# A change to a kernel

A Trainium2 kernel in raw Bass. Each change is traced through the code before it is run; then its result is given, and at the end why.

## The inputs

From the reference program:

~~~python
kernel_name = 'mk_seq_preln_d1_jaxref_r4_237fb2'
~~~

The reference program's inputs, by name, type and shape:

~~~text
L0_attn_x: float32 [4, 1024, 256]
L0_attn_wq: float32 [256, 1024]
L0_attn_wk_down: float32 [256, 64]
L0_attn_wv_down: float32 [256, 64]
L0_attn_wk_up: float32 [32, 128]
L0_attn_wv_up: float32 [32, 128]
L0_attn_wo: float32 [1024, 256]
L0_ffn_attn_mask: bool [1024, 1024]
L0_ffn_Wg: float32 [256, 16]
L0_ffn_Wq: float32 [16, 256, 64]
L0_ffn_bq: float32 [16, 64]
L0_ffn_Wkv: float32 [16, 256, 128]
L0_ffn_bkv: float32 [16, 128]
L0_ffn_Wo: float32 [16, 64, 256]
L0_ffn_bo: float32 [256]
L0_ffn_ln_g: float32 [256]
L0_ffn_ln_b: float32 [256]
~~~

## The kernel

This version passes the check below. Parts that the changes do not touch are left out, as marked.

~~~python
from contextlib import ExitStack
import concourse.bass as bass
from concourse import mybir
B, T, D = 4, 1024, 256
NH, NKV, DH, DL = 8, 2, 128, 32
HG = NH // NKV
P = 128
TT = T // P
CH = 512
NC = T // CH
CT = CH // P
ND = D // P
KS = 3 * DL
KM = KS + 2
EPS = 1e-5
# ... lines 16 to 31 left out
def mx_units():
    out = []
    for t in range(TT):
        w = (t % CT + 1) * P
        per = HG if HG * w <= 2 * CH else 2
        out += [(t, h, per, 1, w) for h in range(0, HG, per)]
        if t >= CT:
            out += [(t, h, 2, 0, CH) for h in range(0, HG, 2)]
    return out
MX = mx_units()
NMX = len(MX)
MX_C0 = sum(u[0] < CT for u in MX)
# ... lines 44 to 54 stand in the diff
    return [[u for u in uses if u not in names] for uses in window]
USES_AT = {
    FIRST: [without(WINDOW0, "sum1", "sT1", "rT1", "f2", "f3"), WINDOW1],
    MID: [WINDOW0, WINDOW1],
    LAST: [without(WINDOW0, "xT0", "xT1", "xT2", "xT3", "k0", "k1", "qa0", "qa1", "v"),
# ... lines 60 to 65 stand in the diff
    ACT, ALU, AX = mybir.ActivationFunctionType, mybir.AluOpType, mybir.AxisListType
    with ExitStack() as ctx:
        def sb(name, shape, dtype=F):
            return ctx.enter_context(nc.sbuf_tensor(name, shape, dtype))
        def ps(name, shape, dtype=F):
            return ctx.enter_context(nc.psum_tensor(name, shape, dtype))
        def sem(name):
            return ctx.enter_context(nc.semaphore(name))
        ident = sb("ident", [P, P])
# ... lines 75 to 81 stand in the diff
        wkd = sb("wkd", [P, ND, NKV * DL])
        wvd = sb("wvd", [P, ND, NKV * DL])
        wvo = sb("wvo", [P, NKV, D])
        upT = sb("upT", [P, 2, DL])
        up = sb("up", [DL, 2, DH])
        x = sb("x", [P, B, TT, D])
        xn = sb("xn", [P, TT, D])
        xnT = sb("xnT", [P, ND, T])
        q_hi = sb("q_hi", [P, T], R)
        q_lo = sb("q_lo", [P, T], R)
        k_hi = sb("k_hi", [NKV * DL, T], R)
        k_lo = sb("k_lo", [NKV * DL, T], R)
        v_both = sb("v_both", [P, TT, NKV * DL])
        qs = [sb(f"qs{g}", [KM, NC, HG, CH], R) for g in range(NKV)]
        ks = [sb(f"ks{g}", [KM, T], R) for g in range(NKV)]
        v = [sb(f"v{g}", [P, TT, DL]) for g in range(NKV)]
        pr = sb("pr", [P, 8, HG, CH])
        u_raw = sb("u_raw", [P, CH])
        s_raw = sb("s_raw", [P, CH])
        r_q = sb("r_q", [P, CT, HG])
        r_wide = sb("r_wide", [P, CT, HG, DL])
        uT = [sb(f"uT{g}", [P, T]) for g in range(NKV)]
        mx_part = sb("mx_part", [P, NC, 2, HG, CT])
# ... lines 105 to 133 stand in the diff
        mx_free = sem("mx_free")
        mx_step = sem("mx_step")
        max_ready = sem("max_ready")
        rows_in = sem("rows_in")
        st_full = sem("st_full")
        exp_done = sem("exp_done")
        diag_done = sem("diag_done")
        pair_done = sem("pair_done")
        pv_done = sem("pv_done")
        u_read = sem("u_read")
        wide_ready = sem("wide_ready")
        u_ready = sem("u_ready")
# ... lines 146 to 151 stand in the diff
        xn_ready = sem("xn_ready")
        x1_ready = sem("x1_ready")
        x1b_ready = sem("x1b_ready")
        y_ready = sem("y_ready")
        out_done = sem("out_done")
        carrier = sem("carrier")
        def flat(table):
            return [name for e in range(NE) for name in table[e]]
        def wait_apart(eng, *waits):
            for s, v in waits:
                eng.wait_ge(s, v)
                eng.sem_inc(carrier, 1)
        PV_AHEAD, PAIRS_AHEAD, U_AHEAD, Y_AHEAD = 3, 2, 1, 1
        def pv_count(w, tiles):
            return w * NE + (PV_AHEAD + tiles)
        def pair_count(w, pairs):
            return w * (NE // 2) + (PAIRS_AHEAD + pairs)
        def u_count(w, chunks):
            return w * NC + (U_AHEAD + chunks)
        def y_count(b, chunks):
            return b * NC + (Y_AHEAD + chunks)
        def uses_of(kind):
# ... lines 174 to 181 stand in the diff
        USES_ALL = uses_before(B - 1) + uses_of(LAST)
        def sum0_before(b, g, kind):
            if g:
                return use_no(b, 0, kind, "sum0")
            names = flat(USES_AT[MID][1])
            return uses_before(b) - (len(names) - names.index("sum0"))
# ... lines 188 to 204 stand in the diff
                    sp.dma_start(qs[g][piece * DL:(piece + 1) * DL, c, :, :].bitcast(F), src[:, s].bitcast(F)
                                 ).then_inc(qstack_in[g][c], 16)
            def stack_k(g, c):
                s = slice(c * CH, (c + 1) * CH)
# ... lines 209 to 229 stand in the diff
                if kind != FIRST:
                    put(b - 1, 1)
                wait_apart(sp, (st_full, w * NST + ST_END[7]),
                           (sh_read, use_no(b, 0, kind, "k0") + 1))
                stack_k(0, 0)
                wait_apart(sp, (sh_read, use_no(b, 0, kind, "qa0") + 1))
                stack_q(0, 0)
                wait_apart(sp, (st_full, w * NST + NST),
                           (sh_read, use_no(b, 0, kind, "k1") + 1))
                stack_k(0, 1)
                wait_apart(sp, (sh_read, use_no(b, 0, kind, "qa1") + 1))
                stack_q(0, 1)
                wait_apart(sp, (st_full, w * NST + (NST + ST_END[3])),
                           (sh_read, use_no(b, 1, kind, "qb0") + 1))
                stack_q(1, 0)
                wait_apart(sp, (st_full, w * NST + (NST + ST_END[7])))
                stack_k(1, 0)
                put(b, 0)
                wait_apart(sp, (st_full, w * NST + 2 * NST))
                stack_k(1, 1)
                wait_apart(sp, (sh_read, use_no(b, 1, kind, "qb1") + 1))
                stack_q(1, 1)
            def put(b, c):
                wait_apart(sp, (y_ready, y_count(b, c + 1)))
                sp.dma_start(out_d.rearrange("b (c t p) d -> b c p t d", c=NC, p=P)[b, c], y[:, :, :]
                             ).then_inc(out_done, 16)
            batch(0, FIRST)
            with sp.Fori(1, B - 1) as b:
                batch(b, MID)
            put(B - 2, 1)
            put(B - 1, 0)
            put(B - 1, 1)
            sp.wait_ge(out_done, 16 * y_count(B, 0))
# ... lines 263 to 270 stand in the diff
                off = first_query(c, kt)
                width = CH - off
                if n == 0 or ST[n - 1][0] != e:
                    if kt == 0:
                        pe.wait_ge(rows_in, w * 64 + 32 * (c + 1))
                if not (isinstance(w, int) and w == 0 and n < 2):
                    pe.wait_ge(exp_done, w * NST + (n - 1))
                nc.tensor.matmul(st_ps[n % 2][:, 0:nh * width], ks[g][0:KM, kt * P:(kt + 1) * P],
                                 qs[g][0:KM, c, h0:h0 + nh, off:CH], start=True, stop=True).then_inc(st_full, 1)
            def mx(w, bb, g, n):
                t, h0, nh, own, width = MX[n]
                if n == 0:
                    pe.wait_ge(qstack_in[g][0], (bb + 1) * 16 * 3)
                    pe.wait_ge(kstack_in[g][0], (bb + 1) * 16 * 3)
                if n == MX_C0:
                    pe.wait_ge(qstack_in[g][1], (bb + 1) * 16 * 3)
                    pe.wait_ge(kstack_in[g][1], (bb + 1) * 16 * 3)
# ... lines 288 to 290 left out
                k0 = (t // CT) * CH if own else 0
                bank = mx_ps[n % 2]
                for i in range(nh):
                    last = nc.tensor.matmul(bank[:, i * pitch:i * pitch + width],
                                            qs[g][0:KS, t // CT, h0 + i, t % CT * P:(t % CT + 1) * P],
                                            ks[g][0:KS, k0:k0 + width], start=True, stop=not own)
                    if own:
                        last = nc.tensor.matmul(bank[:, i * pitch + width - P:i * pitch + width],
                                                identb[:, :], maskb[:, :], start=False, stop=True)
                last.then_inc(mx_full, 1)
            def pv(w, g, e):
# ... lines 302 to 306 left out
                if kt == 0 and not (isinstance(w, int) and w == 0 and c == 0):
                    pe.wait_ge(u_read, u_count(w, c))
                if kt >= CT * c:
                    pe.wait_ge(diag_done, w * TT + (kt + 1))
                else:
                    pe.wait_ge(exp_done, w * NST + ST_END[e])
                for h in range(HG):
                    last = nc.tensor.matmul(u_ps[h * DL:(h + 1) * DL, off:CH], v[g][:, kt, :],
                                            pr[:, slot, h, off:CH], start=kt == 0, stop=kt == CT * (c + 1) - 1)
# ... lines 316 to 321 stand in the diff
                    for h in range(HG):
                        last = nc.tensor.matmul(sh_ps[h * DL:(h + 1) * DL, off:CH], ones[:, :],
# ... lines 324 to 369 stand in the diff
                        pe.wait_ge(u_ready, u_count(w, 1))
                    if c == 2:
                        pe.wait_ge(u_ready, u_count(w - 1, 2))
# ... lines 373 to 413 stand in the diff
                mx(0, 0, 0, i)
            def batch(b, kind):
                for g in range(NKV):
                    w = b * 2 + g
                    wn = b * 2 + (g + 1)
                    no_m = kind == LAST and g == 1
# ... lines 420 to 444 left out
            for i, name in enumerate(USES_END):
                fill(name, USES_ALL + i, 2 * B, 0, 0)
        @block.scalar
        def _(act):
            def exps(w, e, sum_before, between=None):
                c, kt = TILES[e]
                off = first_query(c, kt)
                width = CH - off
                slot = e // 2 if e % 2 == 0 else 6 + (e // 2) % 2
# ... lines 454 to 460 stand in the diff
                n0 = ST_END[e - 1] if e else 0
                for n in range(n0, ST_END[e]):
# ... lines 463 to 466 left out
                    nc.scalar.activation(pr[:, slot, h0:h0 + nh, off:CH],
                                         st_ps[n % 2][:, 0:nh * width].rearrange("p (h q) -> p h q", h=nh),
                                         ACT.Exp, scale=SCALE).then_inc(exp_done, 1)
            def copy_u(w, c):
                act.wait_ge(pv_done, pv_count(w, CT if c == 0 else NE))
                if not (isinstance(w, int) and w == 0 and c == 0):
# ... lines 473 to 534 stand in the diff
                    w = b * 2 + g
                    no_before = kind == FIRST and g == 0
                    sums = [None if no_before else sum0_before(b, g, kind),
                            None if no_before else use_no(b, g, kind, "sum1")]
# ... lines 539 to 551 left out
                        exps(b * 2 + 1, 0, use_no(b, 0, kind, "sum0"))
                    elif kind != LAST:
                        exps(b * 2 + 2, 0, use_no(b, 1, kind, "sum0"))
# ... lines 555 to 561 left out
        def _(dve):
            def maxima(w, n):
                t, h0, nh, own, width = MX[n]
                pitch = 2 * CH // nh if width * nh > CH else width
                dve.wait_ge(mx_full, w * NMX + (n + 1))
                nc.vector.tensor_reduce(mx_part[:, t // CT, own, h0:h0 + nh, t % CT],
                                        mx_ps[n % 2][:, 0:nh * pitch].rearrange("p (h k) -> p h k", h=nh)[:, :, 0:width],
# ... lines 569 to 575 stand in the diff
                                            ).then_inc(mx_step, 1)
                    dve.wait_ge(mx_step, w * 3 + 2)
                    m = mx_all[:, :, :]
                nc.vector.tensor_scalar(mx_split[:, 0, :, :], m, -1.0, None, ALU.mult).then_inc(mx_step, 1)
                dve.wait_ge(mx_step, w * 3 + (3 if c else 1))
# ... lines 581 to 619 stand in the diff
                wait_apart(dve, (sh_read, n + 1))
                for t in range(2 * j, 2 * j + 2):
                    last = nc.vector.bn_stats(st2[:, t % CT, :], x[:, b, t, :])
                if j % 2:
                    last.then_inc(ln_step, 1)
            def norm2_stats(steps):
                wait_apart(dve, (ln_step, steps + 1))
                for t in range(CT):
                    last = nc.vector.bn_aggr(mv2[:, t, :], st2[:, t, :])
                last.then_inc(ln_step, 1)
                dve.wait_ge(ln_step, steps + 2)
                nc.vector.tensor_scalar(var2[:, :], mv2[:, :, 1], 1.0 + EPS, EPS * EPS, ALU.mult, ALU.add
                                        ).then_inc(var_ready, 1)
            def norm2_apply(b, c, powers, steps):
                dve.wait_ge(out_done, y_count(b, c) * 16)
                for t in range(CT):
                    last = nc.vector.scalar_tensor_tensor(out=y[:, t, :], in0=x[:, b, c * CT + t, :], scalar=mv2[:, t, 0:1],
                                                          in1=lng[:, :], op0=ALU.subtract, op1=ALU.mult)
                last.then_inc(ln_step, 1)
                dve.wait_ge(ln_step, steps + 3)
                dve.wait_ge(rstd_ready, powers)
                dve.wait_ge(x1b_ready, b * NC + (c + 1))
                for t in range(CT):
                    last = nc.vector.scalar_tensor_tensor(out=y[:, t, :], in0=y[:, t, :], scalar=rstd2[:, t:t + 1],
                                                          in1=x1b[:, t, :], op0=ALU.mult, op1=ALU.add)
                last.then_inc(y_ready, 1)
            def low(name, n, nb):
# ... lines 647 to 661 stand in the diff
                nc.vector.memset(ks[g][KS:KM, :].bitcast(F), 1.0)
# ... lines 663 to 682 stand in the diff
                if name[0] in "kq":
                    low(name, n, b + 1)
                if name[:2] == "sT":
                    reciprocals(n)
                if name == "rT0":
                    divide(w, g, 0, n)
                if name == "rT1":
                    divide(w - 1, 1 - g, 1, n)
# ... lines 691 to 697 stand in the diff
                    no_m = kind == LAST and g == 1
                    for e in range(NE):
# ... lines 700 to 721 stand in the diff
                            norm2_apply(b - 1 if g == 0 else b, 1 - g, powers + 1, steps)
                            steps, powers = steps + 3, powers + 1
                return steps, powers
            batch(0, FIRST)
            with dve.Fori(1, B - 1) as b:
                batch(b, MID)
            steps, powers = batch(B - 1, LAST)
# ... lines 729 to 735 left out
        def _(pool):
            pool.sem_inc(pair_done, PAIRS_AHEAD)
            pool.sem_inc(y_ready, Y_AHEAD)
            pool.sem_inc(out_done, 16 * Y_AHEAD)
            nc.gpsimd.memset(ident[:, :], 0.0).then_inc(const_step, 1)
# ... lines 741 to 747 left out
            nc.gpsimd.tensor_copy(identb[:, :], ident[:, :]).then_inc(consts_ready, 1)
            def rsqrt(out, in_, n, count):
                pool.wait_ge(var_ready, count)
                nc.gpsimd.tensor_tensor(out, in_, minus_half[:, 0:n], ALU.pow).then_inc(rstd_ready, 1)
            def diagonal(w, e):
# ... lines 753 to 757 left out
                nc.gpsimd.affine_select(out=blk, in_=blk, compare_op=ALU.is_ge, fill=0.0, base=0,
                                        pattern=[[0, HG], [1, P]], channel_multiplier=-1).then_inc(diag_done, 1)
            def pair(w, e):
# ... lines 761 to 763 left out
                if kt >= CT * c:
                    pool.wait_ge(diag_done, w * TT + (kt + 1))
                else:
                    pool.wait_ge(exp_done, w * NST + ST_END[e])
                even = pr[:, e // 2, :, off:CH]
                nc.gpsimd.tensor_tensor(even, even, pr[:, 6 + (e // 2) % 2, :, off:CH], ALU.add).then_inc(pair_done, 1)
            def take_v(g):
                nc.gpsimd.tensor_copy(v[g][:, :, :], v_both[:, :, g * DL:(g + 1) * DL]).then_inc(v_ready, 1)
            def add_bias(b, c, reads):
                pool.wait_ge(sh_read, reads)
                pool.wait_ge(y_ready, y_count(b, c))
# ... lines 775 to 794 stand in the diff
                        if e % 2:
                            pair(w, e)
                        for name in USES_AT[kind][g][e]:
                            if name in ("f1", "f3"):
                                cc = int(name[1]) // 2
                                rsqrt(rstd2[:, :], var2[:, :], CT, powers + 1)
                                powers = powers + 1
                                add_bias(b - cc, cc, use_no(b, g, kind, name) + 1)
# ... lines 803 to 812 left out
            powers = batch(B - 1, LAST)
# ... lines 814 to 833 left out
~~~

## The check

Each version is built for the chip and then run in the instruction-level simulator with its race detector on. The run must end, and the outputs must be finite and agree with the reference within bounds. A version can fail by a data race, a semaphore race, a deadlock, NaN or inf, wrong values, a read of memory that it has not written, or a refusal by the build. The simulator fills memory that was never written with NaN and refuses most reads of bytes that still belong to an earlier tile. The race detector takes semaphore waits and drains, with what follows from them, as order. Queue order serves between TensorE's matmuls and transposes, except in the row-tile case below; on another engine it does not order a compute instruction's write after an earlier compute instruction's read, whatever the distance. It also counts as data races, when nothing orders them, two engines on one PSUM bank and 32-partition quadrant, reads included; two matmuls from different row tiles of one tiling mode into one bank and quadrant; and two Pool instructions in which different Q7 cores both read or both write the same 16 partitions, the cores being counted from each operand's start partition. A wait on an engine's compute instruction covers its earlier compute instructions. Most reads of SBUF or PSUM bytes last written under another tensor's name are refused, padding included.

## Change 1, to the kernel above

~~~diff
--- before.py
+++ after.py
@@ -44,11 +44,12 @@
 MX_AT = [1, 1, 1, 1, 1, 1, 2, 2, 2, 2, 3, 3]
 MX_FROM = [sum(MX_AT[:e]) for e in range(NE)]
 assert sum(MX_AT) == NMX and NMX % 2 == 0 and NST % 2 == 0 and NE == 12
-USES_START = ["wqT0", "wqT1", "wqT2", "wqT3", "upT", "wq", "wo", "xT0", "xT1", "k0", "qa0", "xT2", "xT3",
-              "k1", "qa1", "v", "qb0", "qb1", "m0"]
+USES_START = ["wqT0", "wqT1", "wqT2", "wqT3", "upT", "wq", "xT0", "xT1", "k0", "qa0", "xT2", "xT3",
+              "k1", "qa1", "wo", "v", "qb0", "qb1", "m0"]
+SETUP = USES_START.index("xT0")
 FIRST, MID, LAST = 0, 1, 2
-WINDOW0 = [[], ["m1", "sum1"], ["sT1"], ["rT1", "xT0"], ["f2", "xT1"], ["f3", "m0"], ["sum0", "xT2"],
-           ["sT0", "xT3"], ["rT0", "k0"], ["qa0", "k1"], ["v"], ["qa1"]]
+WINDOW0 = [[], ["m1", "sum1"], ["xT0", "sT1"], ["xT1", "rT1"], ["xT2", "f2"], ["f3", "m0"], ["xT3", "sum0"],
+           ["k0", "sT0"], ["qa0", "rT0"], ["k1"], ["qa1"], ["v"]]
 WINDOW1 = [[], ["m1", "sum1"], ["sT1"], ["rT1", "qb0"], ["qb1"], ["m0"], ["sum0"],
            ["sT0"], ["rT0"], ["f0"], ["f1"], []]
 def without(window, *names):
@@ -60,6 +61,7 @@
            without(WINDOW1, "qb0", "qb1", "m0")],
 }
 USES_END = ["sum1", "sT1", "rT1", "f2", "f3"]
+ADD_AT = {9: 6, 11: 8}
 APPLY_AT = [8, 11]
 def program(nc, x_d, wq_d, wkd_d, wvd_d, wku_d, wvu_d, wo_d, lng_d, lnb_d, out_d):
     F, R, BF = mybir.dt.float32, mybir.dt.float32r, mybir.dt.bfloat16
@@ -75,7 +77,7 @@
         identb = sb("identb", [P, P], BF)
         maskb = sb("maskb", [P, P], BF)
         ones = sb("ones", [P, DL])
-        minus_half = sb("minus_half", [P, TT])
+        minus_half = sb("minus_half", [P, B * TT])
         lng = sb("lng", [P, D])
         lnb = sb("lnb", [P, D])
         wqk = sb("wqk", [P, ND, NH * DL])
@@ -105,29 +107,33 @@
         mx_all = sb("mx_all", [P, HG, CT])
         mx_split = sb("mx_split", [P, 2, HG, CT], R)
         mx_row = sb("mx_row", [2 * HG * CT, P], R)
-        st1 = sb("st1", [P, TT, 6])
-        mv1 = sb("mv1", [P, TT, 2])
-        var1 = sb("var1", [P, TT])
-        rstd1 = sb("rstd1", [P, TT])
+        st1 = sb("st1", [P, B, TT, 6])
+        mv1 = sb("mv1", [P, B, TT, 2])
+        var1 = sb("var1", [P, B, TT])
+        rstd1 = sb("rstd1", [P, B, TT])
         st2 = sb("st2", [P, CT, 6])
         mv2 = sb("mv2", [P, CT, 2])
         var2 = sb("var2", [P, CT])
         rstd2 = sb("rstd2", [P, CT])
         x1b = sb("x1b", [P, CT, D])
         y = sb("y", [P, CT, D])
-        wq_in = pr[:, 0, :, :].rearrange("p a b -> p (a b)").rearrange("p (c n) -> p c n", c=ND)
+        wq_in_sb = pr[:, 0, :, :].rearrange("p a b -> p (a b)").rearrange("p (c n) -> p c n", c=ND)
         wo_in = pr[:, 1, :, :].rearrange("p a b -> p (a b)").rearrange("p (h n) -> p h n", h=NH)
         wqT = pr[:, 2, :, :].rearrange("p a b -> p (a b)").rearrange("p (h n) -> p h n", h=NH)
         mx_ps = [ps(f"mx_ps{i}", [P, 2 * CH]) for i in range(2)]
         st_ps = [ps(f"st_ps{i}", [P, CH]) for i in range(2)]
         u_ps = ps("u_ps", [P, CH])
         sh_ps = ps("sh_ps", [P, CH])
+        start_ps = [sh_ps, st_ps[0], st_ps[1], u_ps]
         weights_in = sem("weights_in")
+        wq_in = sem("wq_in")
+        wo_sem = sem("wo_sem")
         x0_in = sem("x0_in")
         x_in = sem("x_in")
         const_step = sem("const_step")
         consts_ready = sem("consts_ready")
         sh_full = sem("sh_full")
+        start_read = [sem(f"start_read{i}") for i in range(4)]
         sh_read = sem("sh_read")
         hi_ready = sem("hi_ready")
         mx_full = sem("mx_full")
@@ -146,6 +152,7 @@
         v_ready = sem("v_ready")
         qstack_in = [[sem(f"qstack_in{g}{c}") for c in range(NC)] for g in range(NKV)]
         kstack_in = [[sem(f"kstack_in{g}{c}") for c in range(NC)] for g in range(NKV)]
+        quad_done = sem("quad_done")
         ln_step = sem("ln_step")
         var_ready = sem("var_ready")
         rstd_ready = sem("rstd_ready")
@@ -174,8 +181,18 @@
             return sum(len(flat(USES_AT[kind][g])) for g in range(NKV))
         def uses_before(b):
             if isinstance(b, int) and b == 0:
-                return len(USES_START)
-            return (b - 1) * uses_of(MID) + (len(USES_START) + uses_of(FIRST))
+                return 0
+            return (b - 1) * uses_of(MID) + uses_of(FIRST)
+        def start_bank(name):
+            return start_ps[USES_START.index(name) % len(start_ps)]
+        def start_sem(name):
+            return start_read[USES_START.index(name) % len(start_ps)]
+        def start_full(name):
+            return USES_START.index(name) + 1
+        def wait_start(eng, name):
+            eng.wait_ge(start_sem(name), USES_START.index(name) // len(start_ps) + 1)
+        def sh_fills(n):
+            return n + (len(USES_START) + 1)
         def use_no(b, g, kind, name):
             before = len(flat(USES_AT[kind][0])) if g else 0
             return uses_before(b) + (before + flat(USES_AT[kind][g]).index(name))
@@ -188,17 +205,17 @@
         block = ctx.enter_context(nc.Block())
         @block.sync
         def _(sp):
-            sp.dma_start(x[:, 0, :, :], x_d[0].rearrange("(t p) d -> p t d", p=P)).then_inc(x0_in, 16)
-            sp.dma_start(wq_in, wq_d.rearrange("(c p) n -> p c n", p=P)).then_inc(weights_in, 16)
             sp.dma_start(up[:, 0, :], wku_d).then_inc(weights_in, 16)
             sp.dma_start(up[:, 1, :], wvu_d).then_inc(weights_in, 16)
+            sp.dma_start(wq_in_sb, wq_d.rearrange("(c p) n -> p c n", p=P)).then_inc(wq_in, 16)
+            sp.dma_start(x[:, 0, :, :], x_d[0].rearrange("(t p) d -> p t d", p=P)).then_inc(x0_in, 16)
             sp.dma_start(wkd[:, :, :], wkd_d.rearrange("(c p) n -> p c n", p=P)).then_inc(weights_in, 16)
             sp.dma_start(wvd[:, :, :], wvd_d.rearrange("(c p) n -> p c n", p=P)).then_inc(weights_in, 16)
-            sp.dma_start(wo_in, wo_d.rearrange("(h p) n -> p h n", p=P)).then_inc(weights_in, 16)
+            sp.dma_start(wo_in, wo_d.rearrange("(h p) n -> p h n", p=P)).then_inc(wo_sem, 16)
+            for b in range(1, B):
+                sp.dma_start(x[:, b, :, :], x_d[b].rearrange("(t p) d -> p t d", p=P)).then_inc(x_in, 16)
             sp.dma_start(lng[:, :], lng_d[None, :].to_broadcast([P, D])).then_inc(weights_in, 16)
             sp.dma_start(lnb[:, :], lnb_d[None, :].to_broadcast([P, D])).then_inc(weights_in, 16)
-            for b in range(1, B):
-                sp.dma_start(x[:, b, :, :], x_d[b].rearrange("(t p) d -> p t d", p=P)).then_inc(x_in, 16)
             def stack_q(g, c):
                 s = slice(c * CH, (c + 1) * CH)
                 for piece, src in enumerate((q_hi, q_hi, q_lo)):
@@ -209,21 +226,19 @@
                 for piece, src in enumerate((k_hi, k_lo, k_hi)):
                     sp.dma_start(ks[g][piece * DL:(piece + 1) * DL, s].bitcast(F),
                                  src[g * DL:(g + 1) * DL, s].bitcast(F)).then_inc(kstack_in[g][c], 16)
-            def after_use(name):
-                sp.wait_ge(sh_read, USES_START.index(name) + 1)
-            after_use("k0")
+            wait_start(sp, "k0")
             stack_k(0, 0)
-            after_use("qa0")
+            wait_start(sp, "qa0")
             stack_q(0, 0)
-            after_use("k1")
+            wait_start(sp, "k1")
             stack_k(0, 1)
-            after_use("qa1")
+            wait_start(sp, "qa1")
             stack_q(0, 1)
             stack_k(1, 0)
             stack_k(1, 1)
-            after_use("qb0")
+            wait_start(sp, "qb0")
             stack_q(1, 0)
-            after_use("qb1")
+            wait_start(sp, "qb1")
             stack_q(1, 1)
             def batch(b, kind):
                 w = b * 2
@@ -263,8 +278,14 @@
         @block.tensor
         def _(pe):
             def shared(n):
-                if not (isinstance(n, int) and n == 0):
+                if isinstance(n, int) and n == 0:
+                    wait_start(pe, USES_START[(len(USES_START) - 1) // 4 * 4])
+                else:
                     pe.wait_ge(sh_read, n)
+            def starting(name):
+                i = USES_START.index(name)
+                if i >= len(start_ps):
+                    wait_start(pe, USES_START[i - len(start_ps)])
             def st(w, g, n):
                 e, h0, nh = ST[n]
                 c, kt = TILES[e]
@@ -316,6 +337,9 @@
                 last.then_inc(pv_done, 1)
             def sums(w, c):
                 pairs = [e for e in range(0, NE, 2) if TILES[e][0] == c]
+                if c:
+                    pairs = [pairs[0], pairs[-1]]
+                    pe.wait_ge(quad_done, w + 1)
                 for e in pairs:
                     off = first_query(*TILES[e])
                     pe.wait_ge(pair_done, pair_count(w, e // 2 + 1))
@@ -324,46 +348,57 @@
                                                 pr[:, e // 2, h, off:CH], start=e == pairs[0], stop=e == pairs[-1])
                 return last
             def fill(name, n, w, wn, nb):
-                shared(n)
+                bank = sh_ps
+                if n is None:
+                    starting(name)
+                    bank = start_bank(name)
+                else:
+                    shared(n)
                 c = int(name[-1]) if name[-1].isdigit() else 0
                 kind = name.rstrip("0123456789")
                 if kind == "xT":
-                    pe.wait_ge(xn_ready, nb + 1)
+                    pe.wait_ge(xn_ready, nb * TT + (1 if n is None else 2 * c - 5))
                     for i in range(2):
                         for d in range(ND):
                             j = 2 * i + d
-                            last = nc.tensor.transpose(sh_ps[:, j * P:(j + 1) * P],
+                            last = nc.tensor.transpose(bank[:, j * P:(j + 1) * P],
                                                        xn[:, 2 * c + i, d * P:(d + 1) * P], ident[:, :])
                 elif kind == "k":
+                    if n is None:
+                        pe.wait_ge(weights_in, 4 * 16)
+                        wait_start(pe, f"xT{2 * c}")
+                        wait_start(pe, f"xT{2 * c + 1}")
                     for d in range(ND):
-                        last = nc.tensor.matmul(sh_ps[0:NKV * DL, :], wkd[:, d, :],
+                        last = nc.tensor.matmul(bank[0:NKV * DL, :], wkd[:, d, :],
                                                 xnT[:, d, c * CH:(c + 1) * CH], start=d == 0, stop=d == ND - 1)
                 elif kind in ("qa", "qb"):
+                    if n is None:
+                        wait_start(pe, "wq")
                     for d in range(ND):
                         gq = 0 if kind == "qa" else 1
-                        last = nc.tensor.matmul(sh_ps[:, :], wqk[:, d, gq * P:(gq + 1) * P],
+                        last = nc.tensor.matmul(bank[:, :], wqk[:, d, gq * P:(gq + 1) * P],
                                                 xnT[:, d, c * CH:(c + 1) * CH], start=d == 0, stop=d == ND - 1)
                 elif kind == "v":
                     for t in range(TT):
                         for d in range(ND):
-                            last = nc.tensor.matmul(sh_ps[:, t * NKV * DL:(t + 1) * NKV * DL],
+                            last = nc.tensor.matmul(bank[:, t * NKV * DL:(t + 1) * NKV * DL],
                                                     xnT[:, d, t * P:(t + 1) * P], wvd[:, d, :],
                                                     start=d == 0, stop=d == ND - 1)
                 elif kind == "m":
                     pe.wait_ge(max_ready, wn * NC + 1 if c == 0 else w * NC + 2)
-                    last = nc.tensor.transpose(sh_ps[0:2 * HG * CT, 0:P],
+                    last = nc.tensor.transpose(bank[0:2 * HG * CT, 0:P],
                                                mx_split[:, :, :, :].rearrange("p a h t -> p (a h t)").bitcast(F),
                                                ident[:, :])
                 elif kind == "sum":
                     last = sums(w - c, c)
                 elif kind == "sT":
                     for t in range(CT):
-                        last = nc.tensor.transpose(sh_ps[:, t * P:(t + 1) * P], s_raw[:, t * P:(t + 1) * P],
+                        last = nc.tensor.transpose(bank[:, t * P:(t + 1) * P], s_raw[:, t * P:(t + 1) * P],
                                                    ident[:, :])
                 elif kind == "rT":
                     pe.wait_ge(wide_ready, w * NC + (1 - c))
                     for t in range(CT):
-                        last = nc.tensor.transpose(sh_ps[:, t * P:(t + 1) * P],
+                        last = nc.tensor.transpose(bank[:, t * P:(t + 1) * P],
                                                    r_wide[:, t, :, :].rearrange("p h l -> p (h l)"), ident[:, :])
                 else:
                     if c == 0:
@@ -373,41 +408,48 @@
                     for i in range(2):
                         t = 2 * c + i
                         for gg in range(NKV):
-                            last = nc.tensor.matmul(sh_ps[:, i * D:(i + 1) * D], uT[gg][:, t * P:(t + 1) * P],
+                            last = nc.tensor.matmul(bank[:, i * D:(i + 1) * D], uT[gg][:, t * P:(t + 1) * P],
                                                     wvo[:, gg, :], start=gg == 0, stop=gg == NKV - 1)
                 last.then_inc(sh_full, 1)
             pe.sem_inc(pv_done, PV_AHEAD)
-            pe.wait_ge(weights_in, 8 * 16)
             pe.wait_ge(consts_ready, 2)
+            pe.wait_ge(wq_in, 16)
             for n in range(4):
-                shared(n)
+                starting(f"wqT{n}")
                 for i in range(2):
                     for d in range(ND):
                         j = 2 * i + d
-                        last = nc.tensor.transpose(sh_ps[:, j * P:(j + 1) * P],
-                                                   wq_in[:, d, (2 * n + i) * DH:(2 * n + i + 1) * DH], ident[:, :])
+                        last = nc.tensor.transpose(start_bank(f"wqT{n}")[:, j * P:(j + 1) * P],
+                                                   wq_in_sb[:, d, (2 * n + i) * DH:(2 * n + i + 1) * DH], ident[:, :])
                 last.then_inc(sh_full, 1)
-            shared(4)
+            pe.wait_ge(weights_in, 4 * 16)
+            starting("upT")
             for i in range(2):
-                last = nc.tensor.transpose(sh_ps[:, i * DL:(i + 1) * DL], up[:, i, :], ident[0:DL, 0:DL])
+                last = nc.tensor.transpose(start_bank("upT")[:, i * DL:(i + 1) * DL], up[:, i, :], ident[0:DL, 0:DL])
             last.then_inc(sh_full, 1)
-            shared(5)
+            starting("wq")
+            wait_start(pe, "wqT3")
+            wait_start(pe, "wqT2")
+            wait_start(pe, "upT")
             for d in range(ND):
                 for h in range(NH):
-                    last = nc.tensor.matmul(sh_ps[:, d * D + h * DL:d * D + (h + 1) * DL],
+                    last = nc.tensor.matmul(start_bank("wq")[:, d * D + h * DL:d * D + (h + 1) * DL],
                                             wqT[:, h, d * P:(d + 1) * P], upT[:, 0, :], start=True, stop=True)
             last.then_inc(sh_full, 1)
-            shared(6)
-            for h in range(NH):
-                gg, j = h // HG, h % HG
-                last = nc.tensor.matmul(sh_ps[j * DL:(j + 1) * DL, gg * D:(gg + 1) * D], upT[:, 1, :],
-                                        wo_in[:, h, :], start=True, stop=True)
-            last.then_inc(sh_full, 1)
-            for n, name in enumerate(USES_START[7:], 7):
+            for name in USES_START[SETUP:]:
+                if name == "wo":
+                    starting("wo")
+                    pe.wait_ge(wo_sem, 16)
+                    for h in range(NH):
+                        gg, j = h // HG, h % HG
+                        last = nc.tensor.matmul(start_bank("wo")[j * DL:(j + 1) * DL, gg * D:(gg + 1) * D],
+                                                upT[:, 1, :], wo_in[:, h, :], start=True, stop=True)
+                    last.then_inc(sh_full, 1)
+                    continue
                 if name == "m0":
                     for i in range(MX_C0):
                         mx(0, 0, 0, i)
-                fill(name, n, 0, 0, 0)
+                fill(name, None, 0, 0, 0)
             for n in range(ST_END[0]):
                 st(0, 0, n)
             for i in range(MX_C0, NMX):
@@ -454,7 +496,7 @@
                 first = isinstance(w, int) and w == 0
                 if e % 2 == 0:
                     if not first:
-                        act.wait_ge(sh_full, sum_before + 1)
+                        act.wait_ge(sh_full, sh_fills(sum_before))
                 elif not (first and e < 4):
                     act.wait_ge(pv_done, pv_count(w, e - 3))
                     act.wait_ge(pair_done, pair_count(w, e // 2 - 1))
@@ -473,62 +515,64 @@
                     act.wait_ge(u_ready, u_count(w, c))
                 nc.scalar.activation(u_raw[:, :], u_ps[:, :], ACT.Copy).then_inc(u_read, 1)
             def read(name, n, w, g, nb):
+                bank = sh_ps if n is not None else start_bank(name)
+                done = sh_read if n is not None else start_sem(name)
                 c = int(name[-1]) if name[-1].isdigit() else 0
                 kind = name.rstrip("0123456789")
                 if kind in ("sT", "rT", "f"):
                     return
-                act.wait_ge(sh_full, n + 1)
+                act.wait_ge(sh_full, start_full(name) if n is None else sh_fills(n))
                 if kind == "xT":
                     dst = xnT[:, :, 2 * c * P:2 * (c + 1) * P].rearrange("p d (i q) -> p i d q", i=2)
-                    nc.scalar.activation(dst, sh_ps[:, :].rearrange("p (i d q) -> p i d q", i=2, d=ND), ACT.Copy
-                                         ).then_inc(sh_read, 1)
+                    nc.scalar.activation(dst, bank[:, :].rearrange("p (i d q) -> p i d q", i=2, d=ND), ACT.Copy
+                                         ).then_inc(done, 1)
                 elif kind == "k":
                     for gg in range(NKV):
                         if not (isinstance(nb, int) and nb == 0):
                             act.wait_ge(kstack_in[gg][c], nb * 16 * 3)
-                    nc.scalar.activation(k_hi[:, c * CH:(c + 1) * CH], sh_ps[0:NKV * DL, :], ACT.Copy
+                    nc.scalar.activation(k_hi[:, c * CH:(c + 1) * CH], bank[0:NKV * DL, :], ACT.Copy
                                          ).then_inc(hi_ready, 1)
                 elif kind in ("qa", "qb"):
                     if kind == "qb":
                         act.wait_ge(qstack_in[0][c], (nb + 1) * 16 * 3)
                     elif not (isinstance(nb, int) and nb == 0):
                         act.wait_ge(qstack_in[1][c], nb * 16 * 3)
-                    nc.scalar.activation(q_hi[:, c * CH:(c + 1) * CH], sh_ps[:, :], ACT.Copy
+                    nc.scalar.activation(q_hi[:, c * CH:(c + 1) * CH], bank[:, :], ACT.Copy
                                          ).then_inc(hi_ready, 1)
                 elif kind == "sum":
-                    nc.scalar.activation(s_raw[:, :], sh_ps[:, :], ACT.Copy).then_inc(sh_read, 1)
+                    nc.scalar.activation(s_raw[:, :], bank[:, :], ACT.Copy).then_inc(done, 1)
                 elif kind == "v":
                     if not (isinstance(nb, int) and nb == 0):
                         act.wait_ge(v_ready, nb * 2)
-                    nc.scalar.activation(v_both[:, :, :].rearrange("p t n -> p (t n)"), sh_ps[:, :], ACT.Copy
-                                         ).then_inc(sh_read, 1)
+                    nc.scalar.activation(v_both[:, :, :].rearrange("p t n -> p (t n)"), bank[:, :], ACT.Copy
+                                         ).then_inc(done, 1)
                 else:
                     wm, gm = (w + 1, 1 - g) if c == 0 else (w, g)
                     if not (isinstance(wm, int) and wm == 0 and c == 0):
                         act.wait_ge(rows_in, wm * 64 + 32 * c)
-                    nc.scalar.activation(mx_row[:, :], sh_ps[0:2 * HG * CT, 0:P], ACT.Copy).then_inc(sh_read, 1)
-                    act.wait_ge(sh_read, n + 1)
+                    nc.scalar.activation(mx_row[:, :], bank[0:2 * HG * CT, 0:P], ACT.Copy).then_inc(done, 1)
+                    if n is None:
+                        wait_start(act, name)
+                    else:
+                        act.wait_ge(sh_read, n + 1)
                     for part in range(2):
                         act.dma_start(qs[gm][KS + part:KS + part + 1, c, :, :].rearrange("p h q -> p (h q)")
                                       .rearrange("p (r q) -> p r q", q=P).bitcast(F),
                                       mx_row[part * HG * CT:(part + 1) * HG * CT, :].bitcast(F)
                                       ).then_inc(rows_in, 16)
+            def setup(name, dst, src):
+                act.wait_ge(sh_full, start_full(name))
+                nc.scalar.activation(dst, src, ACT.Copy).then_inc(start_sem(name), 1)
             for n in range(4):
-                act.wait_ge(sh_full, n + 1)
-                nc.scalar.activation(wqT[:, 2 * n:2 * n + 2, :].rearrange("p h n -> p (h n)"), sh_ps[:, :], ACT.Copy
-                                     ).then_inc(sh_read, 1)
-            act.wait_ge(sh_full, 5)
-            nc.scalar.activation(upT[:, :, :].rearrange("p a l -> p (a l)"), sh_ps[:, 0:2 * DL], ACT.Copy
-                                 ).then_inc(sh_read, 1)
-            act.wait_ge(sh_full, 6)
-            nc.scalar.activation(wqk[:, :, :].rearrange("p d (g l h) -> p (d g) h l", g=NKV, h=HG),
-                                 sh_ps[:, :].rearrange("p (a h l) -> p a h l", h=HG, l=DL), ACT.Copy
-                                 ).then_inc(sh_read, 1)
-            act.wait_ge(sh_full, 7)
-            nc.scalar.activation(wvo[:, :, :].rearrange("p g n -> p (g n)"), sh_ps[:, :], ACT.Copy
-                                 ).then_inc(sh_read, 1)
-            for n, name in enumerate(USES_START[7:], 7):
-                read(name, n, -1, 1, 0)
+                setup(f"wqT{n}", wqT[:, 2 * n:2 * n + 2, :].rearrange("p h n -> p (h n)"), start_bank(f"wqT{n}")[:, :])
+            setup("upT", upT[:, :, :].rearrange("p a l -> p (a l)"), start_bank("upT")[:, 0:2 * DL])
+            setup("wq", wqk[:, :, :].rearrange("p d (g l h) -> p (d g) h l", g=NKV, h=HG),
+                  start_bank("wq")[:, :].rearrange("p (a h l) -> p a h l", h=HG, l=DL))
+            for name in USES_START[SETUP:]:
+                if name == "wo":
+                    setup("wo", wvo[:, :, :].rearrange("p g n -> p (g n)"), start_bank("wo")[:, :])
+                else:
+                    read(name, None, -1, 1, 0)
             exps(0, 0, None)
             def batch(b, kind):
                 for g in range(NKV):
@@ -569,7 +613,8 @@
                                         AX.X, ALU.max).then_inc(mx_free, 1)
             def split_max(w, c, uses_done):
                 dve.wait_ge(mx_free, w * NMX + (NMX if c else MX_C0))
-                dve.wait_ge(sh_full, uses_done)
+                if not (isinstance(uses_done, int) and uses_done == 0):
+                    dve.wait_ge(sh_full, uses_done)
                 m = mx_part[:, 0, 1, :, :]
                 if c:
                     nc.vector.tensor_tensor(mx_all[:, :, :], mx_part[:, 1, 0, :, :], mx_part[:, 1, 1, :, :], ALU.max
@@ -581,39 +626,47 @@
                 nc.vector.scalar_tensor_tensor(out=mx_split[:, 1, :, :], in0=m, scalar=-1.0,
                                                in1=mx_split[:, 0, :, :].bitcast(F), op0=ALU.mult, op1=ALU.subtract
                                                ).then_inc(max_ready, 1)
-            def norm1_stats(bb, half, steps):
-                for t in range(half * CT, (half + 1) * CT):
-                    last = nc.vector.bn_stats(st1[:, t, :], x[:, bb, t, :])
-                if half:
-                    last.then_inc(ln_step, 1)
-                    wait_apart(dve, (ln_step, steps + 1))
+            def norm1_stats(b0, b1, count):
+                for b in range(b0, b1):
                     for t in range(TT):
-                        last = nc.vector.bn_aggr(mv1[:, t, :], st1[:, t, :])
-                    last.then_inc(ln_step, 1)
-                    dve.wait_ge(ln_step, steps + 2)
-                    nc.vector.tensor_scalar(var1[:, :], mv1[:, :, 1], EPS, None, ALU.add).then_inc(var_ready, 1)
-            def norm1_apply(bb, powers):
-                dve.wait_ge(rstd_ready, powers)
-                for t in range(TT):
-                    last = nc.vector.tensor_scalar(xn[:, t, :], x[:, bb, t, :], mv1[:, t, 0:1], rstd1[:, t:t + 1],
-                                                   ALU.subtract, ALU.mult)
+                        last = nc.vector.bn_stats(st1[:, b, t, :], x[:, b, t, :])
+                last.then_inc(ln_step, 1)
+                dve.wait_ge(ln_step, 2 * count - 1)
+                for b in range(b0, b1):
+                    for t in range(TT):
+                        last = nc.vector.bn_aggr(mv1[:, b, t, :], st1[:, b, t, :])
+                last.then_inc(ln_step, 1)
+                dve.wait_ge(ln_step, 2 * count)
+                nc.vector.tensor_scalar(var1[:, b0:b1, :], mv1[:, b0:b1, :, 1], EPS, None, ALU.add
+                                        ).then_inc(var_ready, 1)
+            def norm1_apply(bb, tiles):
+                for t in tiles:
+                    last = nc.vector.tensor_scalar(xn[:, t, :], x[:, bb, t, :], mv1[:, bb, t, 0:1],
+                                                   rstd1[:, bb, t:t + 1], ALU.subtract, ALU.mult)
                 last.then_inc(xn_ready, 1)
+            def add_pair(w, e, h):
+                if h == 0:
+                    dve.wait_ge(pair_done, pair_count(w, e // 2 + 1))
+                first = pr[:, CT // 2, h, :]
+                last = nc.vector.tensor_tensor(first, first, pr[:, e // 2, h, :], ALU.add)
+                if e == 8 and h == HG - 1:
+                    last.then_inc(quad_done, 1)
             def reciprocals(n):
-                dve.wait_ge(sh_full, n + 1)
+                dve.wait_ge(sh_full, sh_fills(n))
                 nc.vector.reciprocal(r_q[:, :, :], sh_ps[:, :].rearrange("p (t h l) -> p t h l", t=CT, h=HG)[:, :, :, 0]
                                      ).then_inc(sh_read, 1)
                 dve.wait_ge(sh_read, n + 1)
                 nc.vector.tensor_copy(r_wide[:, :, :, :], r_q[:, :, :, None].to_broadcast([P, CT, HG, DL])
                                       ).then_inc(wide_ready, 1)
             def divide(w, g, c, n):
-                dve.wait_ge(sh_full, n + 1)
+                dve.wait_ge(sh_full, sh_fills(n))
                 dve.wait_ge(u_read, u_count(w, c + 1))
                 nc.vector.tensor_tensor(uT[g][:, c * CH:(c + 1) * CH], sh_ps[:, :], u_raw[:, :], ALU.mult
                                         ).then_inc(sh_read, 1)
                 dve.wait_ge(sh_read, n + 1)
                 dve.sem_inc(u_ready, 1)
             def residual(b, j, n):
-                dve.wait_ge(sh_full, n + 1)
+                dve.wait_ge(sh_full, sh_fills(n))
                 two = x[:, b, 2 * j:2 * j + 2, :]
                 nc.vector.tensor_tensor(two, sh_ps[:, :].rearrange("p (i d) -> p i d", i=2), two, ALU.add
                                         ).then_inc(sh_read, 1)
@@ -647,15 +700,17 @@
                 c = int(name[-1])
                 kind = name.rstrip("0123456789")
                 order = ["k0", "qa0", "k1", "qa1", "qb0", "qb1"]
-                dve.wait_ge(sh_full, n + 1)
+                bank = sh_ps if n is not None else start_bank(name)
+                done = sh_read if n is not None else start_sem(name)
+                dve.wait_ge(sh_full, start_full(name) if n is None else sh_fills(n))
                 dve.wait_ge(hi_ready, nb * len(order) + (order.index(name) + 1))
                 s = slice(c * CH, (c + 1) * CH)
                 if kind == "k":
-                    nc.vector.tensor_tensor(k_lo[:, s], sh_ps[0:NKV * DL, :], k_hi[:, s].bitcast(F), ALU.subtract
-                                            ).then_inc(sh_read, 1)
+                    nc.vector.tensor_tensor(k_lo[:, s], bank[0:NKV * DL, :], k_hi[:, s].bitcast(F), ALU.subtract
+                                            ).then_inc(done, 1)
                 else:
-                    nc.vector.tensor_tensor(q_lo[:, s], sh_ps[:, :], q_hi[:, s].bitcast(F), ALU.subtract
-                                            ).then_inc(sh_read, 1)
+                    nc.vector.tensor_tensor(q_lo[:, s], bank[:, :], q_hi[:, s].bitcast(F), ALU.subtract
+                                            ).then_inc(done, 1)
             dve.sem_inc(u_ready, U_AHEAD)
             dve.sem_inc(u_read, U_AHEAD)
             for g in range(NKV):
@@ -663,20 +718,23 @@
             nc.vector.memset(ones[:, :], 1.0)
             nc.vector.memset(minus_half[:, :], -0.5).then_inc(consts_ready, 1)
             dve.wait_ge(x0_in, 16)
-            norm1_stats(0, 0, 0)
-            norm1_stats(0, 1, 0)
-            norm1_apply(0, 1)
-            for n, name in enumerate(USES_START):
+            norm1_stats(0, 1, 1)
+            dve.wait_ge(rstd_ready, 1)
+            norm1_apply(0, range(TT))
+            for name in USES_START:
                 if name[0] in "kq":
-                    low(name, n, 0)
-                if name == "m0":
-                    for i in range(MX_C0):
-                        maxima(0, i)
-                    split_max(0, 0, n)
+                    low(name, None, 0)
+                if name == "qb0":
+                    dve.wait_ge(x_in, 16 * (B - 1))
+                    norm1_stats(1, B, 2)
+            for i in range(MX_C0):
+                maxima(0, i)
+            split_max(0, 0, 0)
             for i in range(MX_C0, NMX):
                 maxima(0, i)
-            split_max(0, 1, USES_START.index("m0") + 1)
-            dve.wait_ge(x_in, 16 * (B - 1))
+            split_max(0, 1, start_full("m0"))
+            dve.wait_ge(rstd_ready, 2)
+            dve.wait_ge(weights_in, 6 * 16)
             def use(name, b, g, kind):
                 n = use_no(b, g, kind, name)
                 w = b * 2 + g
@@ -691,7 +749,7 @@
                 if name[0] == "f":
                     residual(b - int(name[1]) // 2, int(name[1]), n)
             def batch(b, kind):
-                steps, powers = (2, 1) if kind == FIRST else (b * 8 - 1, b * 3)
+                steps, powers = (4, 2) if kind == FIRST else (b * 6 + 1, b * 2 + 1)
                 for g in range(NKV):
                     w = b * 2 + g
                     wn = b * 2 + (g + 1)
@@ -700,22 +758,20 @@
                         units = [] if no_m else list(range(MX_FROM[e], MX_FROM[e] + MX_AT[e]))
                         names = list(USES_AT[kind][g][e])
                         for part in range(4):
+                            if g == 0 and e < 2 and kind != LAST:
+                                norm1_apply(b + 1, [4 * e + part])
                             if part == 1 and names:
                                 use(names.pop(0), b, g, kind)
                             if part != 1 and units:
                                 maxima(wn, units.pop(0))
+                            if e in ADD_AT:
+                                add_pair(w, ADD_AT[e], part)
                             if part == 3 and names:
                                 use(names.pop(0), b, g, kind)
                         if MX_FROM[e] < MX_C0 <= MX_FROM[e] + MX_AT[e] and not no_m:
-                            split_max(wn, 0, use_no(b, g, kind, "m1") + 1)
+                            split_max(wn, 0, sh_fills(use_no(b, g, kind, "m1")))
                         if e == NE - 1 and not no_m:
-                            split_max(wn, 1, use_no(b, g, kind, "m0") + 1)
-                        if g == 0 and kind != LAST:
-                            if e < 2:
-                                norm1_stats(b + 1, e, steps)
-                            if e == 2:
-                                norm1_apply(b + 1, powers + 1)
-                                steps, powers = steps + 2, powers + 1
+                            split_max(wn, 1, sh_fills(use_no(b, g, kind, "m0")))
                         if ("f3" if g == 0 else "f1") in USES_AT[kind][g][e]:
                             norm2_stats(steps)
                         if e == APPLY_AT[g] and (g or kind != FIRST):
@@ -775,20 +831,19 @@
                 nc.gpsimd.tensor_tensor(x1b[:, :, :], x[:, b, c * CT:(c + 1) * CT, :], lnb[:, None, :].to_broadcast([P, CT, D]), ALU.add
                                         ).then_inc(x1b_ready, 1)
             pool.wait_ge(consts_ready, 2)
-            pool.wait_ge(weights_in, 16 * 8)
-            rsqrt(rstd1[:, :], var1[:, :], TT, 1)
-            pool.wait_ge(sh_read, USES_START.index("v") + 1)
+            rsqrt(rstd1[:, 0, :], var1[:, 0, :], TT, 1)
+            wait_start(pool, "v")
             take_v(0)
             take_v(1)
+            rsqrt(rstd1[:, 1:B, :].rearrange("p b t -> p (b t)"), var1[:, 1:B, :].rearrange("p b t -> p (b t)"),
+                  (B - 1) * TT, 2)
+            pool.wait_ge(weights_in, 16 * 6)
             diagonal(0, 0)
             def batch(b, kind):
-                powers = 1 if kind == FIRST else b * 3
+                powers = 2 if kind == FIRST else b * 2 + 1
                 for g in range(NKV):
                     w = b * 2 + g
                     for e in range(1, NE):
-                        if g == 0 and e == 2 and kind != LAST:
-                            rsqrt(rstd1[:, :], var1[:, :], TT, powers + 1)
-                            powers = powers + 1
                         c, kt = TILES[e]
                         if kt >= CT * c:
                             diagonal(w, e)
~~~

### Trace

1. The hunks in order:
 - Use lists: `wo` moves to index 14, `SETUP` = 6, WINDOW0 is reordered, and `ADD_AT` is new.
 - Tiles: `minus_half`, `st1`, `mv1`, `var1` and `rstd1` grow by a B axis. `start_ps` rotates sh_ps, st_ps[0], st_ps[1], u_ps. New semaphores are `wq_in`, `wo_sem`, `start_read[0..3]` and `quad_done`.
 - Counting: batch uses are numbered from 0, and `sh_fills(n)` = n + 20.
 - SP: the loads are reordered. `weights_in` now counts up0, up1, wkd, wvd, lng and lnb.
 - PE: start fills rotate banks, sums read fewer pairs, and `weights_in` waits are at 4*16.
 - ACT and DVE: reads go from the rotating bank. DVE computes the norm1 statistics of batches 1..3 at once and adds pairs into slot 2.
 - Pool: one rsqrt serves the three later batches.

2. Start banks. Indices are wqT0..3 = 0..3, upT 4, wq 5, xT0 6, xT1 7, k0 8, qa0 9, xT2 10, xT3 11, k1 12, qa1 13, wo 14, v 15, qb0 16, qb1 17, m0 18. `starting(name)` waits for index i-4, and each name increments `start_read[i%4]` once (ACT, or DVE in `low`). For semaphore 0 the sequence is wqT0, upT, k0, k1, qb0, giving 1..5, each after the previous one through PE. For k0, ACT reads first and DVE waits for `hi_ready`, so the two readers do not share the bank at once.

3. Operands of the start fills. `k0` waits for xT0 (semaphore 2 >= 2) and xT1 (semaphore 3 >= 2). `k1` waits for xT2 and xT3 at 3. `qa0` waits for wq. `v` follows k1 on PE, so all of xnT is written. `wq` waits for wqT2, wqT3 and upT; wqT0 and wqT1 were covered by `starting("upT")` and `starting("wq")`.

4. Does the first steady use of a bank meet an old reader? `st(0,0,0)` writes st_ps[0], last held by qb1. It waits for `rows_in` >= 32, which follows m0; m0 waits for `max_ready`, which DVE gives after `low("qb1")`. st_ps[1] held m0, and the same rows_in wait covers its ACT read. u_ps held v: `pv` waits for `diag_done`, Pool waited for the exps, and ACT read v before those. sh_ps held qb0, and `shared(0)` waits for index 16. No conflict is left.

5. Counts. 19 start fills plus n + 1 give n + 20, as `sh_fills` has it. `split_max(0,0,0)` skips a wait for the first write of mx_split, which nothing has read. `split_max(0,1,19)` waits for m0's transpose. `hi_ready` order k0, qa0, k1, qa1, qb0, qb1 matches both the start list and the windows.

6. Norm counts. Two norm1_stats calls give ln_step 4 and var_ready 2. FIRST then adds one norm2: 7 and 3, equal to b*6+1 and b*2+1 at b=1. MID adds 6 and 2. `xn_ready` is 1 after the start, then 8 per batch; xT c of batch nb needs 1 + 8(nb-1) + 2c+2 = 8nb + 2c - 5, the printed count. xn is rewritten at e 0 and 1 after DVE waited for k1's fill, which follows xT3 on PE.

7. Pair adds. At e=9 DVE adds slot 3 into slot 2; at e=11 it adds slot 4. Slots 3 and 4 come from pairs 6 and 8, done by Pool at e=7 and e=9, and `pair_done` is waited for at part 0. Sum1 reads slots 2 and 5 after `quad_done >= w+1`. Does anything order the second read of slot 2 after the first write on DVE? With maxima present, e=11 part 0 takes unit 17, whose bank reuse would rest on unit 15's `mx_free` from e=10. That PE wait is in lines left out, so the edge is not confirmed by print. In LAST g=1, `norm2_stats` after f1 at e=10 has DVE wait for its own later ln_step, which covers the e=9 adds.

8. pr aliases. Slots 0, 1 and 2 first hold wq, wo and wqT. `exps` runs after ACT's `setup("wo")`, which waited for PE's fill 15, so slot 1 is free. Slots 0 and 2 were read earlier still.

9. The start loads. SP issues up0, up1, wkd and wvd onto `weights_in`, then, with no wait, lng and lnb onto the same semaphore: 6 * 16 = 96 in total. PE runs `pe.wait_ge(weights_in, 4 * 16)` before transposing `up`, and again before k0 reads `wkd`; v reads `wvd` later. Must the 64 come from the first four? SP has no wait between wvd and lng, so all six can be in flight. The Trainium skill's DMA page ("DMA: Bandwidth & Descriptors") states that completion is not FIFO per issuing engine and that DMAs in flight sharing one semaphore can fill each other's counts. For example, early increments of lng and lnb can help fill the 64 while wkd and wvd are still landing.

10. Does another wait close that? `wq_in >= 16` is a separate load placed after up and before wkd; it says nothing about wkd or wvd. `x0_in` likewise says nothing about wkd or wvd. The full waits, `weights_in` at 6*16, are on DVE and Pool, and DVE's comes after its start lows, too late for k0. Before the change PE waited for 8*16, all eight loads, so no subset could meet it. `x_in` at 16*(B-1) takes all its loads, and the kstack and qstack waits take their full batches of three; only this wait is partial.

11. Wait-for cycles at the start: SP's loads do not wait. stack_q(0,c) follows qa, and qb waits for qstack_in[0][c]. Pool waits for v, then var_ready 2, which needs x_in and qb0. No cycle appears.

12. Ranking. The partial wait of step 9 is met first, at PE's upT fill, and stands on every schedule as a wait that different increments can meet. The unordered read of wkd follows from it. The printed arithmetic elsewhere holds. The forecast is a semaphore race on `weights_in`; a pass would need the checker to take DMA issue order as completion order.

Verdict before the run: it fails with a semaphore race (chance of passing: 9 in 100).

### Result

The version failed with a semaphore race.

~~~text
SemaphoreRace: PE (I-280) waits for semaphore $100 weights_in >= 64, which can be met by SP (I-56) (incremented it to 48), SP (I-57) (incremented it to 64) and also by SP (I-62) (incremented it to 80), SP (I-63) (incremented it to 96): on hardware the wait may pass after either.
~~~

## Trying a fix

Step 9 found this fault: PE's I-280 is the `weights_in` wait for 64; SP's I-56 and I-57 are the `wkd` and `wvd` loads, I-62 and I-63 `lng` and `lnb`. The last two need a semaphore of their own, awaited in full by DVE and Pool.

~~~diff
--- before.py
+++ after.py
@@ -129,4 +129,5 @@
         wq_in = sem("wq_in")
         wo_sem = sem("wo_sem")
+        ln_in = sem("ln_in")
         x0_in = sem("x0_in")
         x_in = sem("x_in")
@@ -215,6 +216,6 @@
             for b in range(1, B):
                 sp.dma_start(x[:, b, :, :], x_d[b].rearrange("(t p) d -> p t d", p=P)).then_inc(x_in, 16)
-            sp.dma_start(lng[:, :], lng_d[None, :].to_broadcast([P, D])).then_inc(weights_in, 16)
-            sp.dma_start(lnb[:, :], lnb_d[None, :].to_broadcast([P, D])).then_inc(weights_in, 16)
+            sp.dma_start(lng[:, :], lng_d[None, :].to_broadcast([P, D])).then_inc(ln_in, 16)
+            sp.dma_start(lnb[:, :], lnb_d[None, :].to_broadcast([P, D])).then_inc(ln_in, 16)
             def stack_q(g, c):
                 s = slice(c * CH, (c + 1) * CH)
@@ -735,5 +736,5 @@
             split_max(0, 1, start_full("m0"))
             dve.wait_ge(rstd_ready, 2)
-            dve.wait_ge(weights_in, 6 * 16)
+            dve.wait_ge(ln_in, 2 * 16)
             def use(name, b, g, kind):
                 n = use_no(b, g, kind, name)
@@ -838,5 +839,5 @@
             rsqrt(rstd1[:, 1:B, :].rearrange("p b t -> p (b t)"), var1[:, 1:B, :].rearrange("p b t -> p (b t)"),
                   (B - 1) * TT, 2)
-            pool.wait_ge(weights_in, 16 * 6)
+            pool.wait_ge(ln_in, 16 * 2)
             diagonal(0, 0)
             def batch(b, kind):
~~~

Only four loads then raise `weights_in`, so 64 needs all of them, and both waits of PE are full. DVE and Pool take `lng` and `lnb` by a full wait for 32. The patch adds one semaphore and leaves no wait for 96. The main risk is a second fault that the first one hid, in the rotating banks, the pair adds or left-out lines; the printed counts agree, so a pass is likelier. Chance of passing: 80 in 100.

The patched version passed the check.

The pass confirms that no increment outside the four loads can now meet PE's waits for 64, and no second fault showed in the simulator; the patched version was not run on a chip. The patch cures the fault and adds no SP wait, so the loads still overlap. It gives up only one more semaphore. Raising PE's waits to `6 * 16` would be another place, but would hold the start fills from `upT` on until `lng` and `lnb` have landed.

## Why change 1 failed

The deciding rule is that a wait must not be met by increments other than those it counts on, unless these are ordered after the wait or after the counted ones. The message states the race, and step 9's page gives the hardware ground. Before the change PE's wait for `8 * 16` took the full total, which protected these reads. By that page a chip could be harmed too: PE could read `wkd` before it lands.

The trace in hindsight. The forecast made before the first run was right, and step 9 decided it. Step 10 rightly found no other wait that closes the gap. Step 7 left the order of DVE's two adds into slot 2 open, because with maxima present, in g=0, it rests on PE's `mx_free` wait in lines left out. The failing run does not settle that; the patched version keeps the same adds and passed the race detector, which settles it for the checker only. The doubts closed in steps 2 to 6, 8 and 11 agree with that pass, since the repair leaves the lines they rest on alone.

To carry over. When a change splits a wait for all loads into an earlier wait for some of them, add up every increment that can reach that semaphore before the wait passes. If the total exceeds the waited value, the increments that the wait does not count must be ordered after the wait or after the counted ones, or go to a semaphore of their own; otherwise the wait must take the full total.
